# A change to a kernel

A Trainium2 kernel in raw Bass. Each change is traced through the code before it is run; then its result is given, and at the end why.

## The inputs

From the reference program:

~~~python
kernel_name = 'mk_adaln_attn_ffn_d1_seqx_r4_bd2cd5'
~~~

The reference program's inputs, by name, type and shape:

~~~text
x: float32 [16, 256, 256]
itok_B_0_8: int32 [16]
itok_B_0_15: int32 [16]
L0_cond_W1: float32 [10, 256, 64]
L0_cond_b1: float32 [10, 64]
L0_cond_W2: float32 [10, 64, 256]
L0_cond_b2: float32 [10, 256]
L0_cond_gamma: float32 [10, 256]
L0_cond_beta: float32 [10, 256]
L0_attn_segment_pos: int32 [2, 512]
L0_attn_Wq: float32 [256, 256]
L0_attn_Wk: float32 [16, 256]
L0_attn_Wv: float32 [16, 256]
L0_attn_Wf: float32 [256, 256]
L0_attn_bf: float32 [256]
L0_cond2_fc1_w: float32 [1024, 256]
L0_cond2_fc1_b: float32 [1024]
L0_cond2_fc2_w: float32 [192, 1024]
L0_cond2_fc2_b: float32 [192]
L0_cond2_experts_w: float32 [16, 64, 1024]
L0_cond2_experts_b: float32 [16, 64]
L0_ffn_w1_w: float32 [1024, 256]
L0_ffn_w1_s: float32 [1024]
L0_ffn_w2_w: float32 [1024, 256]
L0_ffn_w2_s: float32 [1024]
L0_ffn_h1_w: float32 [1024, 1024]
L0_ffn_h1_s: float32 [1024]
L0_ffn_h2_w: float32 [1024, 1024]
L0_ffn_h2_s: float32 [1024]
L0_ffn_w3_w: float32 [256, 1024]
L0_ffn_w3_s: float32 [256]
~~~

## The kernel

This version passes the check below. Parts that the changes do not touch are left out, as marked.

~~~python
from contextlib import ExitStack
import numpy as np
import concourse.bass as bass
from concourse import mybir
F32 = mybir.dt.float32
F32R = mybir.dt.float32r
BF16 = mybir.dt.bfloat16
I32 = mybir.dt.int32
U16 = mybir.dt.uint16
ALU = mybir.AluOpType
ACT = mybir.ActivationFunctionType
AX = mybir.AxisListType
P = 128
B, T, D = 16, 256, 256
KD = D // P
NT = T // P
TOK = B * T
L, A = 10, 64
NH, HD = 16, 16
NP = NH // 2
SLOT = 64
MAX_ROW = 3 * HD
SLOTS = 3
V_ROWS = ((MAX_ROW + 2, 14), (SLOT + MAX_ROW + 2, 2))
HID = 1024
KH = HID // P
E, PART = 16, 64
SHARED = D - PART
EPS = 1e-5
QSCALE = HD ** -0.5
HEAD = 1
HEAD_STARTED = "xa_split expert_split y_ready yc_split out_ready unit_mm act_ready y_stored x1_stored x1_out out_stored c12_ready low_step".split()
TW = 512
TILES = TOK // TW
BT = TW // T
# ... lines 36 to 38 left out
FFN_COLS = W3_AT + KH * D
HALF = HID // 2
KB = HALF // P
PAIRS = TOK // (2 * TW)
CHUNKS = 2 * KB
A11, A12, A22, S1, S2, S3, S4, A21 = range(8)
STORED = 7
FACTORS = (A11, A12, S2, S3, A22, S1, S4)
PRODUCTS = len(FACTORS)
P1, P2, P6, P7, P4, P5, P3 = range(PRODUCTS)
OPERANDS = 2 * PRODUCTS + 4
OP_RING = 3
W_LOADS = 2 * 2 * PRODUCTS
W_RING = 7
W_PIECES = 6
CHECKED = CHUNKS + W_PIECES
HOMES = (dict(b11=0, b12=1, b21=2, b22=3, t1=0, t2=4, t3=1, t4=2, c11=5, c21=4, c22=1, c12=2),
         dict(b11=5, b12=2, b21=4, b22=1, t1=5, t2=0, t3=2, t4=4, c11=3, c21=0, c22=2, c12=4))
def operand_home(o):
    if o < 2 * PRODUCTS:
        return HOMES[o // PRODUCTS][("b11", "b21", "t2", "t3", "t4", "t1", "b22")[o % PRODUCTS]]
    return HOMES[1][("c11", "c21", "c22", "c12")[o - 2 * PRODUCTS]]
LATE = (2, 5)
FILLS = 6
UNITS = 2 * FILLS
PIECE = FFN_COLS // W_PIECES
TWO_PAD = 1
WARM_LOADS, WARM_NORM = 9, 14
FIRST_BANKS = (4, 5, 6, 7, 4, 5, 0, 1)
def max_unit(u):
    return (0, 2 * u, 2) if u < 4 else (1, u - 4, 1)
def score_fill(f):
    if f in LATE:
        return 4 * LATE.index(f), 4, P, P
    return 2 * [0, 1, None, 2, 3][f], 2, 0, 0
def build(nc, x_t, x_tok, lang, expert, cond_w1, cond_w2, cond_vec, w_q, w_kv, w_f, b_f, ident_d, mask_d, key_row_d,
          fc1_w, fc1_b, fc2_w, fc2_b, exp_w, exp_b, ffn_d, hid_d, ffn_s, out_t):
    ctx = ExitStack()
    with ctx:
        def sb(name, shape, dt=F32, where=ctx):
            return where.enter_context(nc.sbuf_tensor(name, shape, dt))
        def sem(name):
            return ctx.enter_context(nc.semaphore(name))
        banks = [ctx.enter_context(nc.psum_tensor(f"bank{i}", [P, 512], F32)) for i in range(8)]
        ring, side, max_bank, score_bank = banks[0:2], banks[2:4], banks[4:6], banks[6:8]
        ffn_scratch = nc.dram_tensor("ffn_scratch", (P, FFN_COLS), F32).ap()
        hid_scratch = nc.dram_tensor("hid_scratch", (2, STORED, P, KB, HALF), F32).ap()
        x1_scratch = nc.dram_tensor("x1_scratch", (P, KD, TOK), F32).ap()
        y_scratch = nc.dram_tensor("y_scratch", (P, KD, TOK), F32).ap()
# ... lines 88 to 104 left out
        before_ring.close()
        w_ring = sb("w_ring", [P, W_RING, KB // 2, HALF], F32R)
        SC_W1, SC_W2, SC_H1, SC_H2 = (scales[:, i * KH:(i + 1) * KH] for i in range(4))
        SC_W3 = scales[:, 4 * KH:4 * KH + KD]
        s = {}
        for name in """
                warm_made sp_settled pool_settled dve_settled raw_loaded const_loaded ffn_copied ffn_loaded const_made ident_made row_made
                front_loaded hidden_mm hidden_out adapted_mm u_out norm_t_mm norm_t_out q_mm q_hi q_low q_moved kv_mm keys_hi keys_out kv_out v_t_mm values_out
                stats_ready moments_ready veps_ready rstd_ready norm_ready
                max_mm max_out m2_hi m2_ready max_t_mm max_t_out maxima_moved
                score_mm exp_done masked early_mm early_out late_mm late_out
                pv_t_mm recip_done att_out att_t_mm att_t_out proj_mm x1_out resid_loaded x1_stored
                phase2_over fc1_hi_made fc1_split fc2_loaded fc2_hi_made fc2_split
# ... lines 118 to 150 left out
        kv = sb("kv", [P, T], F32, one)
        q_t1 = sb("q_t1", [P, NP, T], F32R, one)
        keys1 = sb("keys1", [P, 2, T], F32R, one)
        key_row = sb("key_row", [P, 4], F32, one)
        ident_b = sb("ident_b", [P, P], BF16, one)
        mask = sb("mask", [P, 4, P], BF16, one)
# ... lines 157 to 163 left out
        q_t, keys = [q_t0, q_t1, q_t2], [keys0, keys1, keys2]
# ... lines 165 to 173 left out
        att_t = sb("att_t", [P, KD, T], F32, one)
        resid = sb("resid", [P, KD, T], F32, one)
        x1 = sb("x1", [P, KD, T], F32, one)
# ... lines 177 to 189 left out
        def g_hi(k):
            return g_parts[k // (KH // 2)][:, 0, k % (KH // 2), :]
        def g_lo(k):
            return g_parts[k // (KH // 2)][:, 1, k % (KH // 2), :]
# ... lines 194 to 200 left out
        u3 = sb("u3", [P, KB, TW], F32, three)
        sil = sb("sil", [P, 2, TW], F32, three)
        resid2 = sb("resid2", [P, 2, KD, TW], F32, three)
        outs = sb("outs", [P, KD, TW], F32, three)
        three.close()
        warm = att[:, :, :].bitcast(BF16)
        block = ctx.enter_context(nc.Block())
        def is_first(n):
            return isinstance(n, int) and n == 0
        def all_iterations(eng, iteration):
            iteration(-1, 2, True, True, False, False)
            iteration(0, 0, True, True, True, False)
            with eng.Fori(0, (B - 4) // SLOTS) as third:
                for step in (1, 2, 3):
                    iteration(SLOTS * third + step, step % SLOTS, True, True, True, True)
            iteration(B - 3, 1, True, True, True, True)
            iteration(B - 2, 2, False, True, True, True)
            iteration(B - 1, 0, False, False, True, True)
        def settle(eng, name):
            eng.sem_inc(s[name], 1)
        @block.sync
        def _(sp):
            def language(n):
                return sp.value_load(lang[0:1, bass.ds(n, 1)], min_val=0, max_val=L - 1)
            def load_inputs(n, l):
                sp.wait_ge(s["adapted_mm"], n)
                sp.dma_start(xt[:, :, :], x_t[:, :, bass.ds(n * T, T)]).then_inc(s["front_loaded"], 16)
                sp.dma_start(w1c[:, :, 0:A], cond_w1[bass.ds(l, 1)].rearrange("a p k h -> p (a k) h")).then_inc(s["front_loaded"], 16)
                sp.dma_start(w2c[:, :], cond_w2[bass.ds(l, 1)].rearrange("a p h -> p (a h)")).then_inc(s["front_loaded"], 16)
            def load_rest(n, l):
                sp.wait_ge(s["u_out"], n)
                sp.wait_ge(s["norm_t_out"], n)
                settle(sp, "sp_settled")
                sp.dma_start(xtok[:, :, :], x_tok[bass.ds(n, 1)].rearrange("a p t d -> p (a t) d")).then_inc(s["front_loaded"], 16)
                sp.dma_start(vec[:, :], cond_vec[bass.ds(l, 1)].rearrange("a p c -> p (a c)")).then_inc(s["front_loaded"], 16)
            def load_front(n):
                l = language(n)
                load_inputs(n, l)
                load_rest(n, l)
            def load_resid(b):
                if not is_first(b):
                    sp.wait_ge(s["x1_out"], HEAD + KD * b)
                sp.dma_start(resid[:, :, :], x_t[:, :, bass.ds(b * T, T)]).then_inc(s["resid_loaded"], 16)
            def move_queries(n, slot):
                sp.wait_ge(s["q_low"], n + 1)
                settle(sp, "sp_settled")
                for i, part in enumerate((q_high, q_rest, q_high)):
                    for par in range(2):
                        row = SLOT * par + HD * i
                        sp.dma_start(q_t[slot][row:row + HD, :, :].bitcast(F32), part[:, par, :].bitcast(F32)).then_inc(s["q_moved"], 16)
            def move_maxima(n, slot):
                sp.wait_ge(s["max_t_out"], n + 1)
                settle(sp, "sp_settled")
                for par in range(2):
                    for part in range(2):
                        row, at = SLOT * par + MAX_ROW + part, (2 * par + part) * NP
                        sp.dma_start(q_t[slot][row:row + 1, :, :].bitcast(F32), m_t[at:at + NP, :].bitcast(F32)).then_inc(s["maxima_moved"], 16)
            def store_x1(b):
                sp.wait_ge(s["x1_out"], HEAD + KD * (b + 1))
                sp.dma_start(x1_scratch[:, :, bass.ds(b * T, T)], x1[:, :, :]).then_inc(s["x1_stored"], 16)
            def store_ffn():
                sp.dma_start(ffn_scratch[:, :], ffn_d).then_inc(s["ffn_copied"], 16)
            def load_ffn():
                sp.wait_ge(s["ffn_copied"], 16)
                sp.dma_start(ffn_w[:, :].bitcast(F32), ffn_scratch[:, :]).then_inc(s["ffn_loaded"], 16)
            def expert_ids(t):
                return [sp.value_load(expert[0:1, t * BT + j:t * BT + j + 1], min_val=0, max_val=E - 1) for j in range(BT)]
            def load_expert(t, ids):
                if t:
                    sp.wait_ge(s["expert_split"], HEAD + BT * t)
                for j, e in enumerate(ids):
                    sp.dma_start(exp_raw[:, j], exp_w[bass.ds(e, 1)].rearrange("a p k h -> p (a k) h")).then_inc(s["expert_loaded"], 16)
            def load_expert_bias(t, ids):
                if t:
                    sp.wait_ge(s["y_ready"], HEAD + (1 + BT) * t)
                    settle(sp, "sp_settled")
                for j, e in enumerate(ids):
                    sp.dma_start(fc2_bias[SHARED - P:P, 1 + j:2 + j], exp_b[bass.ds(e, 1)].rearrange("a p o -> p (a o)")).then_inc(s["bias_loaded"], 16)
            def load_x(t):
                sp.wait_ge(s["xa_split"], HEAD + t)
                sp.dma_start(xa[:, :, :], x1_scratch[:, :, t * TW:(t + 1) * TW]).then_inc(s["xa_loaded"], 16)
            def store_y(t):
                sp.wait_ge(s["y_ready"], HEAD + (1 + BT) * (t + 1))
                sp.dma_start(y_scratch[:, :, t * TW:(t + 1) * TW], y[:, :, :]).then_inc(s["y_stored"], 16)
            def load_y(t):
                sp.wait_ge(s["yc_split"], HEAD + t)
                sp.dma_start(yc[:, :, :], y_scratch[:, :, t * TW:(t + 1) * TW]).then_inc(s["yc_loaded"], 16)
            def load_w(pair, j):
                if j >= W_RING:
                    sp.wait_ge(s["h_mm"], KB * (2 * PRODUCTS * pair + (j - W_RING) // 2 + 1))
                elif pair:
                    sp.wait_ge(s["h_mm"], KB * (2 * PRODUCTS * (pair - 1) + (j + W_LOADS - W_RING) // 2 + 1))
                layer, i = divmod(j // 2, PRODUCTS)
                k = KB // 2 * (j % 2)
                sp.dma_start(w_ring[:, j % W_RING].bitcast(F32), hid_scratch[layer, FACTORS[i], :, k:k + KB // 2, :]).then_inc(w_loaded[j % W_RING], 16)
            def load_resid2(pair):
                if pair:
                    sp.wait_ge(s["out_ready"], HEAD + 2 * KD * pair)
                for half in range(2):
                    at = (2 * pair + half) * TW
                    sp.dma_start(resid2[:, half], x1_scratch[:, :, at:at + TW]).then_inc(s["resid2_loaded"], 16)
            sp.dma_start(xt[:, :, :], x_t[:, :, 0:T]).then_inc(s["front_loaded"], 16)
            sp.dma_start(xtok[:, :, :], x_tok[0]).then_inc(s["front_loaded"], 16)
            sp.dma_start(ident[:, :], ident_d).then_inc(s["const_loaded"], 16)
            sp.dma_start(wq[:, :, :], w_q).then_inc(s["const_loaded"], 16)
            sp.dma_start(wkv[:, :, :], w_kv).then_inc(s["const_loaded"], 16)
            sp.dma_start(wf[:, :, :], w_f).then_inc(s["const_loaded"], 16)
            sp.dma_start(bf[:, :], b_f).then_inc(s["const_loaded"], 16)
            sp.dma_start(mask[:, :, :], mask_d).then_inc(s["const_loaded"], 16)
            sp.dma_start(key_row[:, :], key_row_d).then_inc(s["const_loaded"], 16)
            load_resid(0)
            for k in range(KD):
                sp.dma_start(fc1_raw[:, k, :], fc1_w[:, k]).then_inc(s["raw_loaded"], 16)
            sp.dma_start(fc1_bias[:, :], fc1_b).then_inc(s["raw_loaded"], 16)
            sp.dma_start(scales[:, :], ffn_s).then_inc(s["raw_loaded"], 16)
            load_front(1)
            sp.wait_ge(s["const_made"], 1)
            move_queries(0, 0)
            load_front(2)
            sp.wait_ge(s["const_made"], 3)
            move_queries(1, 1)
            move_maxima(0, 0)
            load_front(3)
            move_queries(2, 2)
            move_maxima(1, 1)
            for c in range(2):
# ... lines 327 to 399 left out
            sp.wait_ge(s["out_stored"], HEAD + 16 * TILES)
        @block.gpsimd
        def _(pool):
            for name in HEAD_STARTED:
                pool.sem_inc(s[name], HEAD)
            nc.gpsimd.memset(q_t[0][:, :, :].bitcast(F32), 0.0).then_inc(s["const_made"], 1)
            nc.gpsimd.memset(half[:, :], -0.5).then_inc(s["const_made"], 1)
            nc.gpsimd.memset(q_t[1][:, :, :].bitcast(F32), 0.0).then_inc(s["const_made"], 1)
            for slot in range(SLOTS):
                nc.gpsimd.memset(values[slot][:, :, :], 0.0).then_inc(s["const_made"], 1)
            pool.wait_ge(s["const_made"], 3 + SLOTS)
            for slot in range(SLOTS):
                nc.gpsimd.memset(values[slot][:, :, HD:HD + 1], 1.0).then_inc(s["const_made"], 1)
            nc.gpsimd.memset(q_t[2][:, :, :].bitcast(F32), 0.0).then_inc(s["const_made"], 1)
            nc.gpsimd.memset(ones[:, :], 1.0).then_inc(s["const_made"], 1)
            pool.wait_ge(s["const_loaded"], 112)
            nc.gpsimd.tensor_copy(ident_b[:, :], ident[:, :]).then_inc(s["ident_made"], 1)
            def rstd_of(n):
                pool.wait_ge(s["veps_ready"], n + 1)
                if is_first(n):
                    pool.wait_ge(s["const_made"], 2)
                nc.gpsimd.tensor_tensor(rstd[:, :], veps[:, :], half[:, :], ALU.pow).then_inc(s["rstd_ready"], 1)
            def causal(b, f):
                pool.wait_ge(s["exp_done"], UNITS * b + 2 * f + 2)
                settle(pool, "pool_settled")
                first = score_fill(f)[0]
                v = p1[:, first // 4] if f in LATE else p0[:, first // 2]
                v = v.rearrange("p a c t -> p (a c) t")[:, :, 0:P]
                nc.gpsimd.affine_select(out=v, in_=v, compare_op=ALU.is_ge, fill=0.0, base=0,
                                        pattern=[[0, v.shape[1]], [1, P]], channel_multiplier=-1).then_inc(s["masked"], 1)
# ... lines 430 to 458 left out
            def combine(c, i):
                if i:
                    pool.wait_ge(s["comb_made"], 4 * c + i)
                else:
                    pool.wait_ge(comb_loaded[c % 2], 32 * (c // 2 + 1))
                out, in0, in1, op = [(S1, A21, A22, ALU.add), (S2, S1, A11, ALU.subtract), (S3, A11, A21, ALU.subtract), (S4, A12, S2, ALU.subtract)][i]
                w = comb[c % 2]
                nc.gpsimd.tensor_tensor(w[:, out, :], w[:, in0, :], w[:, in1, :], op).then_inc(s["comb_made"], 1)
            rstd_of(0)
            all_iterations(pool, iteration)
            pool.wait_ge(s["score_mm"], UNITS * (B - 1))
            def cond2_tile(t):
                pool.wait_ge(s["expert_loaded"], 16 * BT * (t + 1))
                if t:
                    pool.wait_ge(s["unit_mm"], HEAD + (KH + KD) * t)
                settle(pool, "pool_settled")
                for j in range(BT):
                    nc.gpsimd.tensor_copy(fc2b_hi[:, :, j, SHARED - P:P], exp_raw[:, j]).then_inc(s["expert_hi"], 1)
                pool.wait_ge(s["expert_hi"], BT * (t + 1))
                for j in range(BT):
                    nc.gpsimd.tensor_tensor(fc2b_lo[:, :, j, SHARED - P:P], exp_raw[:, j], fc2b_hi[:, :, j, SHARED - P:P].bitcast(F32), ALU.subtract).then_inc(s["expert_split"], 1)
                if t + 2 < CHUNKS:
                    pool.wait_ge(s["act_ready"], HEAD + KH * (t + 1))
                    for i in range(4):
                        combine(t + 2, i)
            for t in range(TILES):
                cond2_tile(t)
            pool.wait_ge(s["expert_split"], HEAD + BT * TILES)
            pool.sem_inc(s["phase2_over"], 1)
        @block.scalar
        def _(act):
            def hidden(n):
                act.wait_ge(s["hidden_mm"], n + 1)
                nc.scalar.activation(h_t[0:A, :], side[0][0:A, 0:T], ACT.Relu, bias=vec[0:A, 4:5]).then_inc(s["hidden_out"], 1)
            def affine(n):
                act.wait_ge(s["norm_t_mm"], n + 1)
                for k in range(KD):
                    last = nc.scalar.activation(norm_t[:, k, :], side[0][:, k * T:(k + 1) * T], ACT.Identity,
                                                bias=vec[:, 2 + k:3 + k], scale=vec[:, k:k + 1])
                last.then_inc(s["norm_t_out"], 1)
            def queries_high(n):
                act.wait_ge(s["q_mm"], n + 1)
                if not is_first(n):
                    act.wait_ge(s["q_moved"], 96 * n)
                nc.scalar.activation(q_high[:, :, :], ring[0][:, :].rearrange("p (a t) -> p a t", a=2), ACT.Copy, scale=QSCALE).then_inc(s["q_hi"], 1)
            def keys_copied(n):
                act.wait_ge(s["kv_mm"], n + 1)
                if not is_first(n):
                    act.wait_ge(s["keys_out"], 2 * n)
                nc.scalar.activation(kv[:, :], ring[1][:, 0:T], ACT.Copy).then_inc(s["kv_out"], 1)
            def keys_high(n, slot):
                act.wait_ge(s["kv_out"], n + 1)
                for par in range(2):
                    nc.scalar.activation(keys[slot][:, par, :], kv[:, :], ACT.Identity,
                                         bias=key_row[:, 2 * par:2 * par + 1], scale=key_row[:, 2 * par + 1:2 * par + 2]).then_inc(s["keys_hi"], 1)
            def exponential(b, u):
                act.wait_ge(s["score_mm"], UNITS * b + u + 1)
                f, par = u // 2, u % 2
                first = score_fill(f)[0]
                dst = p1[:, first // 4, par] if f in LATE else p0[:, first // 2, par]
                nc.scalar.activation(dst.rearrange("p c t -> p (c t)"), score_bank[par][:, :], ACT.Exp).then_inc(s["exp_done"], 1)
            def products_out(b, late):
                act.wait_ge(s["late_mm" if late else "early_mm"], b + 1)
                g = 2 if late else 0
                nc.scalar.activation(pv[:, g:g + 2, :], ring[0 if late else 1][:, :].rearrange("p (g t) -> p g t", g=2),
                                     ACT.Copy).then_inc(s["late_out" if late else "early_out"], 1)
            def attention_out(b):
                act.wait_ge(s["att_t_mm"], b + 1)
                nc.scalar.activation(att_t[:, :, :], side[1][:, :].rearrange("p (k t) -> p k t", k=KD), ACT.Copy).then_inc(s["att_t_out"], 1)
            def maxima_out(n):
                act.wait_ge(s["max_t_mm"], n + 1)
                if not is_first(n):
                    act.wait_ge(s["maxima_moved"], 64 * n)
                nc.scalar.activation(m_t[:, :], max_bank[1][0:4 * NP, 0:T], ACT.Copy).then_inc(s["max_t_out"], 1)
            def iteration(b, slot, front, maxima, softmax, tail):
                if not softmax:
# ... lines 535 to 580 left out
            def low_halves(w):
                return w.bitcast(U16).rearrange("p (n h) -> p n h", h=2)[:, :, 0]
            def load_chunk(c):
                act.wait_ge(s["comb_stored"], 16 * (c - 1))
                act.wait_ge(s["comb_checked"], c - 1)
                act.dma_start(comb[c % 2][:, A11:A11 + 3, :], hid_d[c, :, 0:3, :]).then_inc(comb_loaded[c % 2], 16)
                act.dma_start(comb[c % 2][:, A21, :], hid_d[c, :, 3, :]).then_inc(comb_loaded[c % 2], 16)
            def store_chunk(c):
                act.wait_ge(s["comb_made"], 4 * (c + 1))
                layer, k = divmod(c, KB)
                if c:
                    act.wait_ge(s["comb_stored"], 16 * c)
                act.dma_start(hid_scratch[layer, :, :, k, :].rearrange("s p c -> p s c"), comb[c % 2][:, 0:STORED, :]).then_inc(s["comb_stored"], 16)
            def check_chunk(c):
                act.wait_ge(s["comb_made"], 4 * (c + 1))
                if c:
                    act.wait_ge(s["comb_checked"], c)
                if c > 1:
                    act.wait_ge(s["low_step"], HEAD + c - 1)
                nc.scalar.activation(junk[:, :], low_halves(comb[c % 2][:, 0:STORED, :].rearrange("p s c -> p (s c)")), ACT.Copy,
                                     accum_out=low_sums[:, c:c + 1]).then_inc(s["comb_checked"], 1)
            def check_piece(t):
                act.wait_ge(s["comb_checked"], t + 2)
                nc.scalar.activation(junk[:, 0:PIECE], low_halves(ffn_w[:, t * PIECE:(t + 1) * PIECE]), ACT.Copy,
                                     accum_out=low_sums[:, t + CHUNKS:t + CHUNKS + 1]).then_inc(s["low_step"], 1)
            l = act.value_load(lang[0:1, 0:1], min_val=0, max_val=L - 1)
            act.wait_ge(s["row_made"], 2)
            act.dma_start(w1c[:, :, 0:A], cond_w1[bass.ds(l, 1)].rearrange("a p k h -> p (a k) h")).then_inc(s["front_loaded"], 16)
            act.dma_start(w2c[:, :], cond_w2[bass.ds(l, 1)].rearrange("a p h -> p (a h)")).then_inc(s["front_loaded"], 16)
            act.dma_start(vec[:, :], cond_vec[bass.ds(l, 1)].rearrange("a p c -> p (a c)")).then_inc(s["front_loaded"], 16)
            act.wait_ge(s["warm_made"], 1)
            nc.scalar.activation(warm_row[0:1, :], warm[0:1, 1, 0:1], ACT.Relu)
            act.wait_ge(s["front_loaded"], 80)
            hidden(0)
            affine(0)
            act.wait_ge(s["const_loaded"], 112)
            queries_high(0)
            keys_copied(0)
            keys_high(0, 0)
            all_iterations(act, iteration)
            act.wait_ge(s["ffn_loaded"], 16)
            def cond2_tile(t):
                for m in range(KH):
# ... lines 624 to 636 left out
                    bank = banks[m % 6 if t else FIRST_BANKS[m]]
                    nc.scalar.activation(g_raw[:, m % 2, :], bank[:, :], ACT.Gelu, bias=fc1_bias[:, m:m + 1]).then_inc(s["raw_ready"], 1)
            for t in range(TILES):
                cond2_tile(t)
# ... lines 641 to 683 left out
            def y_high(t):
                act.wait_ge(s["yc_loaded"], 16 * (t + 1))
                act.wait_ge(s["in_mm"], 2 * KH * (t - 1))
                nc.scalar.activation(yc_hi[:, t % 2], yc[:, :, :], ACT.Copy).then_inc(s["yc_hi"], 1)
            def silu(pair, half, m):
                n = 2 * KH * pair + KH * half + m
                act.wait_ge(s["in_mm"], 2 * n + 1)
                if n >= 2:
                    act.wait_ge(s["prod_ready"], n - 1)
                nc.scalar.activation(sil[:, m % 2, :], banks[(2 * m) % 8][:, :], ACT.Silu, scale=SC_W1[:, m:m + 1]).then_inc(s["sil_ready"], 1)
            def hidden_layer(pair, layer):
                run, at, o = 2 * pair + layer, HOMES[layer], PRODUCTS * layer
                sc = (SC_H1, SC_H2)[layer]
                def first_product(m):
                    act.wait_ge(s["h_mm"], KB * (PRODUCTS * run + P1) + m + 1)
                    act.wait_ge(s["c12_ready"], HEAD + KB * run)
                    nc.scalar.activation(u2[:, m, :], banks[m][:, :], ACT.Copy).then_inc(s["p1_out"], 1)
                def gelu(block, row, m, src, made):
                    nc.scalar.activation(x_blk[:, at[block], m], src, ACT.Gelu, scale=sc[:, KB * row + m:KB * row + m + 1]).then_inc(s[made], 1)
                first_product(0)
                first_product(1)
# ... lines 705 to 751 left out
        def _(dve):
            def add_adapted(n):
                dve.wait_ge(s["adapted_mm"], n + 1)
                nc.vector.tensor_tensor(u[:, :, :], side[1][:, :].rearrange("p (t d) -> p t d", t=NT), xtok[:, :, :], ALU.add).then_inc(s["u_out"], 1)
                dve.wait_ge(s["u_out"], n + 1)
                for t in range(NT):
                    nc.vector.bn_stats(stats[:, t, :], u[:, t, :]).then_inc(s["stats_ready"], 1)
                dve.wait_ge(s["stats_ready"], NT * (n + 1))
                settle(dve, "dve_settled")
                for t in range(NT):
                    nc.vector.bn_aggr(moments[:, t, :], stats[:, t, :]).then_inc(s["moments_ready"], 1)
                dve.wait_ge(s["moments_ready"], NT * (n + 1))
                nc.vector.tensor_scalar(veps[:, :], moments[:, :, 1], EPS, None, ALU.add).then_inc(s["veps_ready"], 1)
            def normalise(n):
                dve.wait_ge(s["rstd_ready"], n + 1)
                for t in range(NT):
                    nc.vector.tensor_scalar(norm[:, t, :], u[:, t, :], moments[:, t, 0:1], rstd[:, t:t + 1],
                                            ALU.subtract, ALU.mult).then_inc(s["norm_ready"], 1)
            def keys_low(n, slot):
                dve.wait_ge(s["keys_hi"], 2 * (n + 1))
                for par, rows in enumerate((slice(32, 64), slice(96, 128))):
                    nc.vector.tensor_tensor(keys[slot][rows, par, :], kv[rows, :], keys[slot][rows, par, :].bitcast(F32),
                                            ALU.subtract).then_inc(s["keys_out"], 1)
            def queries_low(n):
                dve.wait_ge(s["q_hi"], n + 1)
                nc.vector.scalar_tensor_tensor(out=q_rest[:, :, :], in0=ring[0][:, :].rearrange("p (a t) -> p a t", a=2), scalar=QSCALE,
                                               in1=q_high[:, :, :].bitcast(F32), op0=ALU.mult, op1=ALU.subtract).then_inc(s["q_low"], 1)
            def values_of(n, slot):
                dve.wait_ge(s["v_t_mm"], n + 1)
                if n in (0, 1, 2) if isinstance(n, int) else False:
                    dve.wait_ge(s["const_made"], 3 + 2 * SLOTS)
                src, at = ring[1][:, T:2 * T].rearrange("p (t c) -> p t c", t=NT), 0
                for row, rows in V_ROWS:
                    nc.vector.tensor_copy(values[slot][:, :, at:at + rows], src[:, :, row:row + rows]).then_inc(s["values_out"], 1)
                    at += rows
            def maximum(n, u):
                dve.wait_ge(s["max_mm"], UNITS * n + u + 1)
                t, first, pairs = max_unit(u)
                nc.vector.tensor_reduce(neg_max[:, t, first:first + pairs, :].rearrange("p c a -> p (c a)"),
                                        max_bank[u % 2][:, :].rearrange("p (c k) -> p c k", c=2 * pairs),
                                        AX.X, ALU.max, negate=True).then_inc(s["max_out"], 1)
            def split_fc1(k):
                dve.wait_ge(s["raw_loaded"], 64)
                nc.vector.tensor_copy(fc1_hi[:, k, :], fc1_raw[:, k, :]).then_inc(s["fc1_hi_made"], 1)
                dve.wait_ge(s["fc1_hi_made"], k + 1)
                nc.vector.tensor_tensor(fc1_lo[:, k, :], fc1_raw[:, k, :], fc1_hi[:, k, :].bitcast(F32), ALU.subtract).then_inc(s["fc1_split"], 1)
            def split_maxima(b):
                dve.wait_ge(s["max_out"], UNITS * (b + 1))
                nm = neg_max[:, :, :, :].rearrange("p t c a -> p t a c")
                nc.vector.tensor_copy(m2[:, :, :, 0, :].bitcast(F32R), nm).then_inc(s["m2_hi"], 1)
                dve.wait_ge(s["m2_hi"], b + 1)
                nc.vector.tensor_tensor(m2[:, :, :, 1, :].bitcast(F32R), nm, m2[:, :, :, 0, :], ALU.subtract).then_inc(s["m2_ready"], 1)
            def attention(b, t):
                dve.wait_ge(s["pv_t_mm"], NT * b + t + 1)
                o = side[t][:, :].rearrange("p (h c) -> p h c", h=NH)
                nc.vector.reciprocal(recip[:, t, :], o[:, :, HD]).then_inc(s["recip_done"], 1)
                dve.wait_ge(s["recip_done"], NT * b + t + 1)
                nc.vector.tensor_tensor(att[:, t, :].rearrange("p (h c) -> p h c", h=NH), o[:, :, 0:HD],
                                        recip[:, t, :].rearrange("p (h c) -> p h c", c=1).broadcast_to([P, NH, HD]), ALU.mult).then_inc(s["att_out"], 1)
            def add_residual(b):
                dve.wait_ge(s["resid_loaded"], 16 * (b + 1))
                dve.wait_ge(s["x1_stored"], HEAD + 16 * b)
                dve.wait_ge(s["proj_mm"], b + 1)
                for m in range(KD):
                    nc.vector.scalar_tensor_tensor(out=x1[:, m, :], in0=side[0][:, m * T:(m + 1) * T], scalar=bf[:, m:m + 1], in1=resid[:, m, :],
                                                   op0=ALU.add, op1=ALU.add).then_inc(s["x1_out"], 1)
# ... lines 818 to 878 left out
            def split_fc2b():
                dve.wait_ge(s["fc2_loaded"], 16)
                dve.wait_ge(s["score_mm"], UNITS * (B - 1))
                for j in range(BT):
                    nc.vector.tensor_copy(fc2b_hi[:, :, j, 0:SHARED - P], fc2_raw[:, :, P:SHARED]).then_inc(s["fc2_hi_made"], 1)
                dve.wait_ge(s["fc2_hi_made"], BT)
                for j in range(BT):
                    nc.vector.tensor_tensor(fc2b_lo[:, :, j, 0:SHARED - P], fc2_raw[:, :, P:SHARED], fc2b_hi[:, :, j, 0:SHARED - P].bitcast(F32),
                                            ALU.subtract).then_inc(s["fc2_split"], 1)
            def split_fc2a():
                nc.vector.tensor_copy(fc2a_hi[:, :, :], fc2_raw[:, :, 0:P]).then_inc(s["fc2_hi_made"], 1)
                dve.wait_ge(s["fc2_hi_made"], 1 + BT)
                nc.vector.tensor_tensor(fc2a_lo[:, :, :], fc2_raw[:, :, 0:P], fc2a_hi[:, :, :].bitcast(F32), ALU.subtract).then_inc(s["fc2_split"], 1)
            def split_x(t):
                dve.wait_ge(s["xa_loaded"], 16 * (t + 1))
                if not is_first(t):
                    dve.wait_ge(s["unit_mm"], HEAD + (KH + KD) * (t - 1) + KH)
                nc.vector.tensor_copy(xa_hi[:, :, :], xa[:, :, :]).then_inc(s["xa_hi"], 1)
                dve.wait_ge(s["xa_hi"], t + 1)
                nc.vector.tensor_tensor(xa_lo[:, :, :], xa[:, :, :], xa_hi[:, :, :].bitcast(F32), ALU.subtract).then_inc(s["xa_split"], 1)
            nc.vector.memset(warm, 0.0).then_inc(s["warm_made"], 1)
            nc.vector.memset(w1c[:, :, :], 0.0).then_inc(s["row_made"], 1)
            nc.vector.memset(h_t[A:A + 1, :], 1.0).then_inc(s["row_made"], 1)
            dve.wait_ge(s["front_loaded"], 80)
            add_adapted(0)
            normalise(0)
            queries_low(0)
            keys_low(0, 0)
            values_of(0, 0)
            all_iterations(dve, iteration)
            def y_low(t):
                dve.wait_ge(s["yc_hi"], t + 1)
                nc.vector.tensor_tensor(yc_lo[:, t % 2], yc[:, :, :], yc_hi[:, t % 2].bitcast(F32), ALU.subtract).then_inc(s["yc_split"], 1)
            def split_first_y():
                dve.wait_ge(s["yc_loaded"], 16)
                dve.wait_ge(s["unit_mm"], HEAD + (KH + KD) * (TILES - 1) + KH)
                nc.vector.tensor_copy(yc_hi[:, 0], yc[:, :, :]).then_inc(s["yc_hi"], 1)
                y_low(0)
            def fold_low():
                dve.wait_ge(s["comb_checked"], CHUNKS)
                dve.wait_ge(s["low_step"], HEAD + W_PIECES)
                nc.vector.tensor_reduce(low_top[:, :], low_sums[:, :], AX.X, ALU.max).then_inc(s["low_step"], 1)
                dve.wait_ge(s["low_step"], HEAD + W_PIECES + 1)
                nc.vector.tensor_scalar(low_bits[:, :], low_top[:, :], 1.0, None, ALU.min).then_inc(s["bits_max"], 1)
            def cond2_tile(t, more):
                if not more:
# ... lines 925 to 944 left out
                dve.wait_ge(s["unit_mm"], HEAD + (KH + KD) * t + KH + 1)
                nc.vector.tensor_scalar(y[:, 0, :], banks[6][:, :], fc2_bias[:, 0:1], None, ALU.add).then_inc(s["y_ready"], 1)
                dve.wait_ge(s["unit_mm"], HEAD + (KH + KD) * t + KH + 2)
                for j in range(BT):
                    nc.vector.tensor_scalar(y[:, 1, j * T:(j + 1) * T], banks[7][:, j * T:(j + 1) * T], fc2_bias[:, 1 + j:2 + j], None, ALU.add).then_inc(s["y_ready"], 1)
            cond2_tile(0, True)
            with dve.Fori(1, TILES - 1) as t:
# ... lines 952 to 957 left out
            def low(pair, o, k):
                dve.wait_ge(s["op_hi"], KB * (OPERANDS * pair + o) + k + 1)
                nc.vector.tensor_tensor(op_lo[:, o % OP_RING, k], x_blk[:, operand_home(o), k], op_hi[:, o % OP_RING, k].bitcast(F32),
                                        ALU.subtract).then_inc(s["op_ready"], 1)
            def gated(pair, half, m):
                n = 2 * KH * pair + KH * half + m
                dve.wait_ge(s["sil_ready"], n + 1)
                dve.wait_ge(s["in_mm"], 2 * n + 2)
                block = HOMES[0][("b11", "b12", "b21", "b22")[2 * (m // KB) + half]]
                nc.vector.scalar_tensor_tensor(out=x_blk[:, block, m % KB], in0=banks[(2 * m + 1) % 8][:, :], scalar=SC_W2[:, m:m + 1],
                                               in1=sil[:, m % 2, :], op0=ALU.mult, op1=ALU.mult).then_inc(s["prod_ready"], 1)
            def hidden_layer(pair, layer):
                run, at, o = 2 * pair + layer, HOMES[layer], PRODUCTS * layer
                def product_done(i, m):
                    dve.wait_ge(s["h_mm"], KB * (PRODUCTS * run + i) + m + 1)
# ... lines 973 to 1043 left out
        def _(pe):
            mm = nc.tensor.matmul
            def adapter_in(n, tail):
                pe.wait_ge(s["front_loaded"], 80 * (n + 1))
                if not is_first(n):
                    pe.wait_ge(s["norm_t_out"], n)
                    if tail:
                        pe.wait_ge(s["x1_out"], HEAD + KD * (n - 3))
                for k in range(KD):
                    last = mm(side[0][:, 0:T], w1c[:, k, :], xt[:, k, :], start=k == 0, stop=k == KD - 1)
                last.then_inc(s["hidden_mm"], 1)
            def adapter_out(n, tail):
                pe.wait_ge(s["hidden_out"], n + 1)
                if not is_first(n):
                    pe.wait_ge(s["u_out"], n)
                    if tail:
                        pe.wait_ge(s["att_t_out"], n - 3)
                for t in range(NT):
                    last = mm(side[1][:, t * D:(t + 1) * D], h_t[:, t * P:(t + 1) * P], w2c[:, :], start=True, stop=True)
                last.then_inc(s["adapted_mm"], 1)
            def norm_transposed(n, tail):
                pe.wait_ge(s["norm_ready"], NT * (n + 1))
                if tail:
                    pe.wait_ge(s["att_out"], NT * (n - 3) + 1)
                for k in range(KD):
                    for t in range(NT):
                        last = nc.tensor.transpose(side[0][:, k * T + t * P:k * T + (t + 1) * P], norm[:, t, k * P:(k + 1) * P], ident[:, :])
                last.then_inc(s["norm_t_mm"], 1)
            def project_queries(n, tail):
                pe.wait_ge(s["norm_t_out"], n + 1)
                if tail:
                    pe.wait_ge(s["late_out"], n - 2)
                elif not is_first(n):
                    pe.wait_ge(s["q_low"], n)
                for m in range(KD):
                    for k in range(KD):
                        last = mm(ring[0][:, m * T:(m + 1) * T], wq[:, k, m * P:(m + 1) * P], norm_t[:, k, :], start=k == 0, stop=k == KD - 1)
                last.then_inc(s["q_mm"], 1)
            def project_keys(n, tail):
                if tail:
                    pe.wait_ge(s["early_out"], n - 2)
                elif not is_first(n):
                    pe.wait_ge(s["values_out"], 2 * n)
                for k in range(KD):
                    last = mm(ring[1][:, 0:T], wkv[:, k, :], norm_t[:, k, :], start=k == 0, stop=k == KD - 1)
                last.then_inc(s["kv_mm"], 1)
            def values_transposed(n):
                pe.wait_ge(s["kv_out"], n + 1)
                for t in range(NT):
                    last = nc.tensor.transpose(ring[1][:, T + t * P:T + (t + 1) * P], kv[:, t * P:(t + 1) * P], ident[:, :])
                last.then_inc(s["v_t_mm"], 1)
            def max_scores(n, slot, u):
                t, first, pairs = max_unit(u)
                dst = max_bank[u % 2]
                if u == 0:
                    pe.wait_ge(s["q_moved"], 96 * (n + 1))
                    pe.wait_ge(s["keys_out"], 2 * (n + 1))
                    if not is_first(n):
                        pe.wait_ge(s["max_out"], UNITS * n)
                elif u == 1 and not is_first(n):
                    pe.wait_ge(s["max_t_out"], n)
                elif u >= 2:
                    pe.wait_ge(s["max_out"], UNITS * n + u - 1)
                seen = P * (t + 1)
                for c in range(pairs):
                    mm(dst[:, 2 * c * seen:2 * (c + 1) * seen].rearrange("p (a k) -> p a k", a=2), q_t[slot][:, first + c, t * P:(t + 1) * P],
                       keys[slot][:, :, 0:seen], start=c == 0, stop=False)
                diag = dst[:, :].rearrange("p (h k) -> p h k", k=seen)[:, :, seen - P:seen]
                mm(diag, ident_b[:, :], mask[:, 0:2 * pairs, :], start=False, stop=True).then_inc(s["max_mm"], 1)
            def maxima_transposed(n):
                pe.wait_ge(s["m2_ready"], n + 1)
                for t in range(NT):
                    last = nc.tensor.transpose(max_bank[1][0:4 * NP, t * P:(t + 1) * P], m2[:, t].rearrange("p a i c -> p (a i c)"), ident[:, :])
                last.then_inc(s["max_t_mm"], 1)
            def scores(b, slot, u):
                if u == 0:
                    pe.wait_ge(s["maxima_moved"], 64 * (b + 1))
                if u >= 2 or not is_first(b):
                    pe.wait_ge(s["exp_done"], UNITS * b + u - 1)
                first, pairs, k0, q0 = score_fill(u // 2)
                par = u % 2
                mm(score_bank[par][:, :].rearrange("p (c t) -> p c t", c=pairs), keys[slot][:, par, k0:k0 + P], q_t[slot][:, first:first + pairs, q0:T],
                   start=True, stop=True).then_inc(s["score_mm"], 1)
            def products(b, slot, late, maxima):
                pe.wait_ge(s["masked"], FILLS * b + (6 if late else 3))
# ... lines 1129 to 1162 left out
            def attention_transposed(b):
                pe.wait_ge(s["att_out"], NT * (b + 1))
                for k in range(KD):
                    for t in range(NT):
                        last = nc.tensor.transpose(side[1][:, k * T + t * P:k * T + (t + 1) * P], att[:, t, k * P:(k + 1) * P], ident[:, :])
                last.then_inc(s["att_t_mm"], 1)
            def project_out(b, front):
                pe.wait_ge(s["att_t_out"], b + 1)
                if front:
                    pe.wait_ge(s["norm_t_out"], b + 4)
                for m in range(KD):
                    for k in range(KD):
                        last = mm(side[0][:, m * T:(m + 1) * T], wf[:, k, m * P:(m + 1) * P], att_t[:, k, :], start=k == 0, stop=k == KD - 1)
                last.then_inc(s["proj_mm"], 1)
            def hidden_tile(bank, m):
                cols = slice(m * P, (m + 1) * P)
                passes = [(w, v, k) for w, v in ((fc1_hi, xa_hi), (fc1_hi, xa_lo), (fc1_lo, xa_hi)) for k in range(KD)]
                for i, (w, v, k) in enumerate(passes):
                    last = mm(bank, w[:, k, cols], v[:, k, :], start=i == 0, stop=i == len(passes) - 1)
                last.then_inc(s["unit_mm"], 1)
# ... lines 1183 to 1293 left out
            def keep_warm(n):
                for _ in range(n):
                    mm(score_bank[0][:, :], warm[:, 1, 0:P], warm[:, 0, :], start=True, stop=True)
# ... lines 1297 to 1320 left out
            def cond2_tile(t, more):
# ... lines 1322 to 1331 left out
                if not more:
                    pe.wait_ge(s["raw_ready"], KH * t + 3)
                    pe.wait_ge(s["bits_max"], 1)
                    mm(banks[2][0:1, 0:1], low_bits[:, :], ones[:, :], start=True, stop=True).then_inc(s["bits_summed"], 1)
                pe.wait_ge(s["y_ready"], HEAD + (1 + BT) * t)
                pe.wait_ge(s["fc2_split"], 1 + BT)
# ... lines 1338 to 1356 left out
                def read(w):
                    return w if dt is F32R else w.bitcast(dt)
                def w_at(at, k, width, m):
                    return read(ffn_w[:, at + k * width + m * P:at + k * width + (m + 1) * P])
                def unit(bank, at, m, half):
                    for k in range(KD):
                        for v in (yc_hi, yc_lo):
                            last = mm(bank, w_at(at, k, HID, m), read(v[:, half, k, :]), start=k == 0 and v is yc_hi, stop=k == KD - 1 and v is yc_lo)
                    last.then_inc(s["in_mm"], 1)
# ... lines 1366 to 1444 left out
def tiles(a):
    a = np.ascontiguousarray(a)
    return np.ascontiguousarray(a.reshape(-1, P, a.shape[-1]).transpose(1, 0, 2))
def kernel(**inputs):
# ... lines 1449 to 1455 left out
    a["x_t"] = tiles(x.reshape(TOK, D).T)
# ... lines 1457 to 1466 left out
    a["w_q"] = tiles(g["L0_attn_Wq"].T.reshape(D, NP, 2, HD).transpose(0, 2, 3, 1).reshape(D, D))
    w_kv = z((D, P), np.float32)
    for at in (0, 16, 32, 64, 80, 96):
        w_kv[:, at:at + HD] = g["L0_attn_Wk"].T
    at = 0
    for row, rows in V_ROWS:
        w_kv[:, row:row + rows] = g["L0_attn_Wv"].T[:, at:at + rows]
        at += rows
    a["w_kv"] = tiles(w_kv)
    a["w_f"] = tiles(g["L0_attn_Wf"].T)
# ... lines 1477 to 1479 left out
    a["mask_d"] = np.broadcast_to(np.where(k > q, -1e30, 0.0), (P, 4, P)).astype(ml_dtypes.bfloat16)
    key_row = z((P, 4), np.float32)
    for par in range(2):
        key_row[SLOT * par + MAX_ROW:SLOT * par + MAX_ROW + 2, 2 * par] = -1.0
        key_row[SLOT * par:SLOT * par + MAX_ROW, 2 * par + 1] = 1.0
    a["key_row_d"] = key_row
    a["fc1_w"] = tiles(g["L0_cond2_fc1_w"].T)
    a["fc1_b"] = g["L0_cond2_fc1_b"].reshape(KH, P).T
    a["fc2_w"] = tiles(g["L0_cond2_fc2_w"].T)
    fc2_b = z((2, P, 1), np.float32)
    fc2_b.reshape(-1)[0:SHARED] = g["L0_cond2_fc2_b"]
    a["fc2_b"] = fc2_b
    a["exp_w"] = g["L0_cond2_experts_w"].reshape(E, PART, KH, P).transpose(0, 3, 2, 1)
# ... lines 1493 to 1499 left out
    for name, v in a.items():
        v = np.ascontiguousarray(v)
        arrays[f"in_{name}"] = v
        args[name] = nc.dram_tensor(f"in_{name}", v.shape, mybir.dt.from_np(v.dtype), kind="ExternalInput").ap()
    out_t = nc.dram_tensor("out_t", (P, KD, TOK), F32, kind="ExternalOutput").ap()
    build(nc, out_t=out_t, **args)
# ... lines 1506 to 1509 left out
~~~

## The check

Each version is built for the chip and then run in the instruction-level simulator with its race detector on. The run must end, and the outputs must be finite and agree with the reference within bounds. A version can fail by a data race, a semaphore race, a deadlock, NaN or inf, wrong values, a read of memory that it has not written, or a refusal by the build. The simulator fills memory that was never written with NaN and refuses most reads of bytes that still belong to an earlier tile.

## Change 1, to the kernel above

~~~diff
--- before.py
+++ after.py
@@ -21,6 +21,9 @@
 SLOT = 64
 MAX_ROW = 3 * HD
 SLOTS = 3
+BLOCK = 32
+RANKS = T // BLOCK - 1
+MASK_ROW = MAX_ROW + 2
 V_ROWS = ((MAX_ROW + 2, 14), (SLOT + MAX_ROW + 2, 2))
 HID = 1024
 KH = HID // P
@@ -71,7 +74,7 @@
     if f in LATE:
         return 4 * LATE.index(f), 4, P, P
     return 2 * [0, 1, None, 2, 3][f], 2, 0, 0
-def build(nc, x_t, x_tok, lang, expert, cond_w1, cond_w2, cond_vec, w_q, w_kv, w_f, b_f, ident_d, mask_d, key_row_d,
+def build(nc, x_t, x_tok, lang, expert, cond_w1, cond_w2, cond_vec, w_q, w_kv, w_f, b_f, ident_d, mask_d, key_row_d, rank_d,
           fc1_w, fc1_b, fc2_w, fc2_b, exp_w, exp_b, ffn_d, hid_d, ffn_s, out_t):
     ctx = ExitStack()
     with ctx:
@@ -108,7 +111,7 @@
         SC_W3 = scales[:, 4 * KH:4 * KH + KD]
         s = {}
         for name in """
-                warm_made sp_settled pool_settled dve_settled raw_loaded const_loaded ffn_copied ffn_loaded const_made ident_made row_made
+                warm_made sp_settled pool_settled dve_settled raw_loaded const_loaded rank_loaded rank_made ranks_moved ffn_copied ffn_loaded const_made ident_made row_made
                 front_loaded hidden_mm hidden_out adapted_mm u_out norm_t_mm norm_t_out q_mm q_hi q_low q_moved kv_mm keys_hi keys_out kv_out v_t_mm values_out
                 stats_ready moments_ready veps_ready rstd_ready norm_ready
                 max_mm max_out m2_hi m2_ready max_t_mm max_t_out maxima_moved
@@ -204,6 +207,7 @@
         outs = sb("outs", [P, KD, TW], F32, three)
         three.close()
         warm = att[:, :, :].bitcast(BF16)
+        rank_raw, rank = x1[0:RANKS, :, :], att_t[0:RANKS, :, :]
         block = ctx.enter_context(nc.Block())
         def is_first(n):
             return isinstance(n, int) and n == 0
@@ -241,6 +245,12 @@
                 if not is_first(b):
                     sp.wait_ge(s["x1_out"], HEAD + KD * b)
                 sp.dma_start(resid[:, :, :], x_t[:, :, bass.ds(b * T, T)]).then_inc(s["resid_loaded"], 16)
+            def move_ranks(slot):
+                sp.wait_ge(s["rank_made"], 1)
+                rows = slice(MASK_ROW, MASK_ROW + RANKS)
+                for to, part, count in ((q_t, 0, NP), (keys, 1, 2)):
+                    sp.dma_start(to[slot][rows, :, :].bitcast(F32),
+                                 rank[:, part, :].rearrange("p (c t) -> p c t", c=1).broadcast_to([RANKS, count, T])).then_inc(s["ranks_moved"], 16)
             def move_queries(n, slot):
                 sp.wait_ge(s["q_low"], n + 1)
                 settle(sp, "sp_settled")
@@ -308,16 +318,21 @@
             sp.dma_start(bf[:, :], b_f).then_inc(s["const_loaded"], 16)
             sp.dma_start(mask[:, :, :], mask_d).then_inc(s["const_loaded"], 16)
             sp.dma_start(key_row[:, :], key_row_d).then_inc(s["const_loaded"], 16)
+            sp.dma_start(rank_raw, rank_d).then_inc(s["rank_loaded"], 16)
             load_resid(0)
             for k in range(KD):
                 sp.dma_start(fc1_raw[:, k, :], fc1_w[:, k]).then_inc(s["raw_loaded"], 16)
             sp.dma_start(fc1_bias[:, :], fc1_b).then_inc(s["raw_loaded"], 16)
             sp.dma_start(scales[:, :], ffn_s).then_inc(s["raw_loaded"], 16)
             load_front(1)
-            sp.wait_ge(s["const_made"], 1)
+            sp.wait_ge(s["const_made"], 2)
+            move_ranks(0)
             move_queries(0, 0)
             load_front(2)
-            sp.wait_ge(s["const_made"], 3)
+            sp.wait_ge(s["const_made"], 5)
+            move_ranks(1)
+            sp.wait_ge(s["const_made"], 7 + 2 * SLOTS)
+            move_ranks(2)
             move_queries(1, 1)
             move_maxima(0, 0)
             load_front(3)
@@ -403,21 +418,24 @@
             for name in HEAD_STARTED:
                 pool.sem_inc(s[name], HEAD)
             nc.gpsimd.memset(q_t[0][:, :, :].bitcast(F32), 0.0).then_inc(s["const_made"], 1)
+            nc.gpsimd.memset(keys[0][:, :, :].bitcast(F32), 0.0).then_inc(s["const_made"], 1)
             nc.gpsimd.memset(half[:, :], -0.5).then_inc(s["const_made"], 1)
             nc.gpsimd.memset(q_t[1][:, :, :].bitcast(F32), 0.0).then_inc(s["const_made"], 1)
+            nc.gpsimd.memset(keys[1][:, :, :].bitcast(F32), 0.0).then_inc(s["const_made"], 1)
             for slot in range(SLOTS):
                 nc.gpsimd.memset(values[slot][:, :, :], 0.0).then_inc(s["const_made"], 1)
-            pool.wait_ge(s["const_made"], 3 + SLOTS)
+            pool.wait_ge(s["const_made"], 5 + SLOTS)
             for slot in range(SLOTS):
                 nc.gpsimd.memset(values[slot][:, :, HD:HD + 1], 1.0).then_inc(s["const_made"], 1)
             nc.gpsimd.memset(q_t[2][:, :, :].bitcast(F32), 0.0).then_inc(s["const_made"], 1)
+            nc.gpsimd.memset(keys[2][:, :, :].bitcast(F32), 0.0).then_inc(s["const_made"], 1)
             nc.gpsimd.memset(ones[:, :], 1.0).then_inc(s["const_made"], 1)
             pool.wait_ge(s["const_loaded"], 112)
             nc.gpsimd.tensor_copy(ident_b[:, :], ident[:, :]).then_inc(s["ident_made"], 1)
             def rstd_of(n):
                 pool.wait_ge(s["veps_ready"], n + 1)
                 if is_first(n):
-                    pool.wait_ge(s["const_made"], 2)
+                    pool.wait_ge(s["const_made"], 3)
                 nc.gpsimd.tensor_tensor(rstd[:, :], veps[:, :], half[:, :], ALU.pow).then_inc(s["rstd_ready"], 1)
             def causal(b, f):
                 pool.wait_ge(s["exp_done"], UNITS * b + 2 * f + 2)
@@ -509,8 +527,9 @@
             def keys_high(n, slot):
                 act.wait_ge(s["kv_out"], n + 1)
                 for par in range(2):
-                    nc.scalar.activation(keys[slot][:, par, :], kv[:, :], ACT.Identity,
-                                         bias=key_row[:, 2 * par:2 * par + 1], scale=key_row[:, 2 * par + 1:2 * par + 2]).then_inc(s["keys_hi"], 1)
+                    rows = slice(SLOT * par, SLOT * par + MASK_ROW)
+                    nc.scalar.activation(keys[slot][rows, par, :], kv[rows, :], ACT.Identity,
+                                         bias=key_row[rows, 2 * par:2 * par + 1], scale=key_row[rows, 2 * par + 1:2 * par + 2]).then_inc(s["keys_hi"], 1)
             def exponential(b, u):
                 act.wait_ge(s["score_mm"], UNITS * b + u + 1)
                 f, par = u // 2, u % 2
@@ -769,7 +788,7 @@
                                             ALU.subtract, ALU.mult).then_inc(s["norm_ready"], 1)
             def keys_low(n, slot):
                 dve.wait_ge(s["keys_hi"], 2 * (n + 1))
-                for par, rows in enumerate((slice(32, 64), slice(96, 128))):
+                for par, rows in enumerate((slice(32, MASK_ROW), slice(SLOT + 32, SLOT + MASK_ROW))):
                     nc.vector.tensor_tensor(keys[slot][rows, par, :], kv[rows, :], keys[slot][rows, par, :].bitcast(F32),
                                             ALU.subtract).then_inc(s["keys_out"], 1)
             def queries_low(n):
@@ -779,7 +798,7 @@
             def values_of(n, slot):
                 dve.wait_ge(s["v_t_mm"], n + 1)
                 if n in (0, 1, 2) if isinstance(n, int) else False:
-                    dve.wait_ge(s["const_made"], 3 + 2 * SLOTS)
+                    dve.wait_ge(s["const_made"], 5 + 2 * SLOTS)
                 src, at = ring[1][:, T:2 * T].rearrange("p (t c) -> p t c", t=NT), 0
                 for row, rows in V_ROWS:
                     nc.vector.tensor_copy(values[slot][:, :, at:at + rows], src[:, :, row:row + rows]).then_inc(s["values_out"], 1)
@@ -900,6 +919,8 @@
             nc.vector.memset(w1c[:, :, :], 0.0).then_inc(s["row_made"], 1)
             nc.vector.memset(h_t[A:A + 1, :], 1.0).then_inc(s["row_made"], 1)
             dve.wait_ge(s["front_loaded"], 80)
+            dve.wait_ge(s["rank_loaded"], 16)
+            nc.vector.tensor_copy(rank.bitcast(F32R), rank_raw).then_inc(s["rank_made"], 1)
             add_adapted(0)
             normalise(0)
             queries_low(0)
@@ -1098,6 +1119,8 @@
                 if u == 0:
                     pe.wait_ge(s["q_moved"], 96 * (n + 1))
                     pe.wait_ge(s["keys_out"], 2 * (n + 1))
+                    if isinstance(n, int) and n < 2:
+                        pe.wait_ge(s["ranks_moved"], 32 * (1 if n == 0 else SLOTS))
                     if not is_first(n):
                         pe.wait_ge(s["max_out"], UNITS * n)
                 elif u == 1 and not is_first(n):
@@ -1109,7 +1132,10 @@
                     mm(dst[:, 2 * c * seen:2 * (c + 1) * seen].rearrange("p (a k) -> p a k", a=2), q_t[slot][:, first + c, t * P:(t + 1) * P],
                        keys[slot][:, :, 0:seen], start=c == 0, stop=False)
                 diag = dst[:, :].rearrange("p (h k) -> p h k", k=seen)[:, :, seen - P:seen]
-                mm(diag, ident_b[:, :], mask[:, 0:2 * pairs, :], start=False, stop=True).then_inc(s["max_mm"], 1)
+                for at in range(0, P, BLOCK):
+                    own = slice(at, at + BLOCK)
+                    last = mm(diag[own, :, own], ident_b[:, own], mask[:, 0:2 * pairs, own], start=False, stop=at + BLOCK == P)
+                last.then_inc(s["max_mm"], 1)
             def maxima_transposed(n):
                 pe.wait_ge(s["m2_ready"], n + 1)
                 for t in range(NT):
@@ -1483,6 +1509,8 @@
         key_row[SLOT * par + MAX_ROW:SLOT * par + MAX_ROW + 2, 2 * par] = -1.0
         key_row[SLOT * par:SLOT * par + MAX_ROW, 2 * par + 1] = 1.0
     a["key_row_d"] = key_row
+    block, r = np.arange(T) // BLOCK, np.arange(1, RANKS + 1)[:, None]
+    a["rank_d"] = np.stack([np.where(block < r, 1.0, 0.0), np.where(block == r, -1e30, 0.0)], 1).astype(np.float32)
     a["fc1_w"] = tiles(g["L0_cond2_fc1_w"].T)
     a["fc1_b"] = g["L0_cond2_fc1_b"].reshape(KH, P).T
     a["fc2_w"] = tiles(g["L0_cond2_fc2_w"].T)
~~~

### Trace

1. The diff, hunk by hunk.
   - Constants: `BLOCK` 32, `RANKS` 7, `MASK_ROW` 50.
   - `build` takes `rank_d`; semaphores `rank_loaded`, `rank_made` and `ranks_moved` are added.
   - `rank_raw` and `rank` are rows 0..6 of `x1` and `att_t`.
   - SP: `move_ranks(slot)` copies into rows 50..56 of `q_t[slot]` and `keys[slot]`; one load of `rank_d`; the `const_made` waits become 2, 5 and 13.
   - Pool: three memsets of `keys`, with counts renumbered.
   - ACT: `keys_high` writes rows 0..49 or 64..113 only. DVE: `keys_low` writes rows 32..49 and 96..113, and the `values_of` wait is 11.
   - DVE copies `rank_raw` to `rank`.
   - PE: a wait on `ranks_moved`, and the mask matmul becomes four 32-row pieces.
   - Host: `rank_d`.

2. Shapes. `np.stack([...], 1)` of two (7, 256) arrays is (7, 2, 256). `x1[0:RANKS, :, :]` is [7, 2, 256] because KD is 2 and T is 256. `rank[:, part, :]` is [7, 256], viewed as [7, 1, 256] and broadcast to [7, 8, 256] for `q_t` or [7, 2, 256] for `keys`. The destinations match, and the leading dimension steps one partition on both sides. Only the source repeats, which a DMA may do. The values go through a DVE copy into an F32R view before reaching the matmul operands. The shapes agree.

3. Arithmetic of the mask. Query row r holds 1 where the query block is below r, and key row r holds -1e30 where the key block equals r. A pair with key block 5 and query block 3 meets only r = 5, giving -1e30. Query block 5 with key block 5 gives 0, and key block 0 is never masked. Both parities of `keys` receive the rows, so a head using q rows 64..113 is masked too. No sum has two -1e30 terms. In `scores` the same rows make `Exp` return 0 for future blocks, which `affine_select` would have cleared anyway. The values stay finite.

4. Diagonal pieces. For `at` = 32, `ident_b[:, 32:64]` against `mask[:, h, 32:64]` yields mask rows 32..63 by columns 32..63. For t = 1, `seen` is 256 and the diagonal is columns 128..255 of each head; pieces 0..3 are query blocks 4..7. Earlier blocks need no mask, and later blocks have the rank rows. Output partitions start at 0, 32, 64 and 96 with 32 rows, legal column tiles. All four use the whole K of 128, so different row tiles do not occur.

5. PSUM flags. Could a piece overwrite rather than add? For u = 0, c = 0 has start and clears the bank over four quadrants; c = 1 writes the other columns. Every addressed column then has its bit set in every quadrant, so each piece adds. Only the piece at 96 has stop; the Trainium skill says `last_mm` acts as 0x0. Matmuls complete in program order, so `last.then_inc(s["max_mm"], 1)` covers all four. How a builder treats a quadrant left without stop is not printed.

6. Who writes `keys` before its first read? Par 0 rows 0..49 come from ACT, 50..56 from the DMA, and 57..127 from the memset. Par 1 has the memset and DMA below 64, ACT in 64..113, and the memset above. `keys_low` turns rows 48 and 49 from -1 into 0 - (-1) = 1, as before, since 48 and 49 are below `MASK_ROW`. Later trips rewrite only ACT's rows, so the rank rows persist. No byte is unwritten.

7. Memset order. The counts are `q_t[0]` 1, `keys[0]` 2, `half` 3, `q_t[1]` 4, `keys[1]` 5, values 6..8, ones columns 9..11, `q_t[2]` 12, `keys[2]` 13 and `ones` 14. SP waits 2, 5 and 13, each after both memsets of its slot. `rstd_of(0)` waits 3, covering `half`. DVE's 11 covers the values. For ACT's first write to `keys[0]`, the chain runs const 3, rstd, norm, `norm_t_out`, `kv_mm`, `kv_out`. Pool waits 8 before later work, which covers `keys[1]`. `keys[2]` precedes `rstd_of(2)` on Pool: each core does its share of the memset before its share of rstd, and completion needs all eight cores. That orders ACT's slot 2 write.

8. Do DMA rows collide with engine rows? `move_ranks` takes 50..56. `move_queries` takes 0..47 and 64..111, `move_maxima` 48, 49, 112 and 113, and `keys_high` stops at 49 before restarting at 64. The partitions are disjoint.

9. Borrowed buffers. `rank_raw` in `x1` is read by DVE long before `add_residual(0)`, which waits `proj_mm`. `att_t` is read by six DMAs; `attention_out(0)` overwrites it after `att_t_mm`. PE's `max_scores(1)` waits for 32 * 3 = 96, the entire total. `iteration(-1, ...)` leads `iteration(0, ...)`, so the later PE work signalling `att_t_mm` follows that wait. The borrow ends in time.

10. The semaphore `ranks_moved`. At n = 0 the wait is 32, while slots 1 and 2 bring the total to 96. Could slot 1's DMA increments help meet 32? The Trainium skill warns that two in-flight DMAs sharing one semaphore can do so. `move_ranks(1)` follows `load_front(2)`, which waits `adapted_mm` 2, `u_out` 2 and `norm_t_out` 2; the last needs PE's `norm_transposed(1)`. If PE issues `max_scores(0, 0, 0)` ahead of that transpose, the 32 is met before slot 1 starts. If it issues it later, the wait is exposed: `queries_high(1)`'s wait on `q_moved` covers other DMAs. PE's `iteration` is left out, so this order is not visible. At n = 1 the wait of 96 is the whole sum and is unambiguous.

11. Deadlock. SP issues the `rank_d` load without waiting; DVE needs `front_loaded` 80, which SP and ACT supply early, and then sets `rank_made`. `move_ranks(0)` needs that and const 2. Const 13 is reached before Pool waits for `const_loaded`. Nothing upstream of these waits needs `max_scores`. No cycle appears in the printed lines.

12. Operand rules. ACT starts at partitions 0 and 64 with 50 rows; DVE starts at 32 and 96 with 18. Bias and scale slices use matching rows. Pool touches SBUF only. No new SBUF tensor is allocated.

13. Weighing. Values, initialisation, borrowing and waits close on printed lines. The riskiest access is PE's read of slot 0's rank rows under `ranks_moved` 32; its isolation from slot 1 rests on `load_front(2)`'s wait for `norm_t_out` 2 and on PE order not shown. A semaphore race is the first alternative. No failure follows from the printed lines, so the forecast is a pass with that reservation.

Verdict before the run: it passes the check (chance of passing: 66 in 100).

### Result

The version failed with a semaphore race.

~~~text
SemaphoreRace: SP (I-149) increments semaphore 108:ranks_moved from 32 to 48 and is not ordered after PE (I-6091)'s wait for it >= 32, which can be met by SP (I-103) (incremented it to 16), SP (I-104) (incremented it to 32) and also by SP (I-104) (incremented it to 32) and this update: on hardware the wait may pass after either.
~~~

## Why change 1 failed

Another version passed the same check. Against the failing version:

~~~diff
--- before.py
+++ after.py
@@ -325,14 +325,11 @@
             sp.dma_start(fc1_bias[:, :], fc1_b).then_inc(s["raw_loaded"], 16)
             sp.dma_start(scales[:, :], ffn_s).then_inc(s["raw_loaded"], 16)
             load_front(1)
-            sp.wait_ge(s["const_made"], 2)
-            move_ranks(0)
+            sp.wait_ge(s["const_made"], 7 + 2 * SLOTS)
+            for slot in range(SLOTS):
+                move_ranks(slot)
             move_queries(0, 0)
             load_front(2)
-            sp.wait_ge(s["const_made"], 5)
-            move_ranks(1)
-            sp.wait_ge(s["const_made"], 7 + 2 * SLOTS)
-            move_ranks(2)
             move_queries(1, 1)
             move_maxima(0, 0)
             load_front(3)
@@ -1119,8 +1116,8 @@
                 if u == 0:
                     pe.wait_ge(s["q_moved"], 96 * (n + 1))
                     pe.wait_ge(s["keys_out"], 2 * (n + 1))
-                    if isinstance(n, int) and n < 2:
-                        pe.wait_ge(s["ranks_moved"], 32 * (1 if n == 0 else SLOTS))
+                    if is_first(n):
+                        pe.wait_ge(s["ranks_moved"], 32 * SLOTS)
                     if not is_first(n):
                         pe.wait_ge(s["max_out"], UNITS * n)
                 elif u == 1 and not is_first(n):
@@ -1134,7 +1131,7 @@
                 diag = dst[:, :].rearrange("p (h k) -> p h k", k=seen)[:, :, seen - P:seen]
                 for at in range(0, P, BLOCK):
                     own = slice(at, at + BLOCK)
-                    last = mm(diag[own, :, own], ident_b[:, own], mask[:, 0:2 * pairs, own], start=False, stop=at + BLOCK == P)
+                    last = mm(diag[own, :, own], ident_b[:, own], mask[:, 0:2 * pairs, own], start=False, stop=True)
                 last.then_inc(s["max_mm"], 1)
             def maxima_transposed(n):
                 pe.wait_ge(s["m2_ready"], n + 1)
~~~

`move_ranks(0)`, `move_ranks(1)` and `move_ranks(2)` each issue two DMAs incrementing `ranks_moved` by 16, so slot 0 brings it to 32 and all three to 96. The first unit of `max_scores` waits for `32 * (1 if n == 0 else SLOTS)`, that is 32 when n is 0. SP (I-103) and (I-104) are likely slot 0's pair, and (I-149) slot 1's first copy. Nothing orders (I-149) after PE's (I-6091) or after the increments that this wait counts, so one increment of slot 0 still missing could be made up by slot 1's.

The rule is stated by the message; the Trainium skill's DMA page gives the same one: DMAs in flight sharing a semaphore can fill each other's count.

In the repair, hunk 1 issues all three moves behind `const_made` 13, and hunk 2 waits once for `32 * SLOTS` = 96, the whole sum. Hunk 2 is the cure: 96 needs every increment. Hunk 1 alone would leave the early wait. The `stop` edit is unrelated to this message.

Whether a chip would be harmed is unclear. SP passes `sp.wait_ge(s["u_out"], n)` and several later waits between the slots without waiting on `ranks_moved`, so these waits do not show slot 0's landing. Not run.

The trace in hindsight. Step 10 found the place: "If it issues it later, the wait is exposed". It then left the question to PE's unprinted order. Step 13 repeated that reservation and named a semaphore race as the first alternative, yet it also said that waits "close on printed lines", which this one did not, and forecast a pass. The order it needed was slot 1's increments after PE's wait for 32, or after slot 0's two increments. The printed SP lines wait only on `q_low`, `adapted_mm`, `u_out`, `norm_t_out` and `const_made` between `move_ranks(0)` and `move_ranks(1)`, and no printed line makes any of these follow PE's wait on `ranks_moved` or slot 0's increments of it. A partial-sum wait with later increments on the same semaphore, and no printed link back from the waiter or from the increments it counts, should have led the forecast.

Step 10 was right that `queries_high(1)`'s wait gives no link: nothing that SP waits for before `move_ranks(1)` follows it.

Step 9 leaned on the order of `iteration` calls, which is suggestive only; the wait of 96 it used does cover all six copies. Step 5 left the missing `stop` open; the passing version sets `stop=True` on each piece, but no run shows whether that mattered.

To carry over. When several DMAs add to one semaphore and a wait asks for less than the full sum, find a printed wait that orders each later increment after that wait or after the increments it counts; otherwise expect a semaphore race, even if the later DMAs seem far behind.
